# A change to a kernel

A Trainium2 kernel in raw Bass. Each change is traced through the code before it is run; then its result is given, and at the end why.

## The inputs

From the reference program:

~~~python
kernel_name = 'mk_gnn_preln_d4_gnn_r16_3c1c4b'
~~~

The reference program's inputs, by name, type and shape:

~~~text
x: float32 [3125, 128]
src: int32 [100000]
dst: int32 [100000]
edge_type_16: int32 [100000]
edge_weight: float32 [100000]
L0_gnn_W1: float32 [128, 128]
L0_gnn_a_src1: float32 [4, 32]
L0_gnn_a_dst1: float32 [4, 32]
L0_gnn_b1: float32 [128]
L0_gnn_W2: float32 [128, 128]
L0_gnn_a_src2: float32 [4, 32]
L0_gnn_a_dst2: float32 [4, 32]
L0_gnn_b2: float32 [128]
L1_gnn_weights: float32 [4, 128, 128]
L2_gnn_Wself1: float32 [128, 128]
L2_gnn_Wneigh1: float32 [128, 128]
L2_gnn_b1: float32 [128]
L2_gnn_Wself2: float32 [128, 128]
L2_gnn_Wneigh2: float32 [128, 128]
L2_gnn_b2: float32 [128]
L2_gnn_Wself3: float32 [128, 128]
L2_gnn_Wneigh3: float32 [128, 128]
L2_gnn_b3: float32 [128]
L2_gnn_Wskip1: float32 [128, 128]
L2_gnn_Wskip2: float32 [128, 128]
L2_gnn_g1: float32 [128]
L2_gnn_beta1: float32 [128]
L2_gnn_g2: float32 [128]
L2_gnn_beta2: float32 [128]
L2_gnn_g3: float32 [128]
L2_gnn_beta3: float32 [128]
L2_gnn_a1: float32 []
L2_gnn_a2: float32 []
L2_gnn_a3: float32 []
L3_gnn_edge_emb_W: float32 [16, 32]
L3_gnn_msg_W: float32 [128, 160]
L3_gnn_msg_b: float32 [128]
L3_gnn_upd_W: float32 [128, 128]
L3_gnn_upd_b: float32 [128]
L3_gnn_ln_g: float32 [128]
L3_gnn_ln_b: float32 [128]
~~~

## The kernel

This version passes the check below. Parts that the changes do not touch are left out, as marked.

~~~python
from contextlib import ExitStack
import concourse.bass as bass
from concourse import mybir
F32 = mybir.dt.float32
BF16 = mybir.dt.bfloat16
I32 = mybir.dt.int32
ALU = mybir.AluOpType
ACT = mybir.ActivationFunctionType
AX = mybir.AxisListType
N = 3125
D = 128
E = 100000
# ... lines 13 to 18 left out
TP = 128
NT = 25
# ... lines 21 to 30 left out
EC = 784
EL = E - (TP - 1) * EC
GB = 14
JUNK = GB * TP
NCH = 808
ROUNDS = 144
GA, GB2, GH = 4, 6, 3
NA, NB = GA * ROUNDS, GB2 * ROUNDS
MC = NCH - NA
RW2 = NB + MC
PAIR = GA + GB2
RING = 3
GATHERED = 6
# ... lines 44 to 48 left out
assert (NA + 2 * NB) % TP == 0 and NCH >= EC + NT - 1 and NB * TP >= MC * TP + NT * NT * (TP - 1) and ROUNDS % GATHERED == 0 and GATHERED % RING == 0
assert TS * NT == N and 0 < XL <= TL <= TP and 0 < EL <= EC and EC % (2 * GB) == 0 and NT == 1 + 3 * 7 + 3
# ... lines 51 to 97 left out
def steps(eng, g, body, order=None, ordered=0):
    for i in range(2):
        body(i, i, True)
    turns(eng, 1, EC // g // 2, 2, body, order, 2 * ordered)
# ... lines 102 to 133 left out
def graph_layers(nc, x, src, dst, etype, eweight, W1, as1, ad1, b1, W2, as2, ad2, b2, LW,
# ... lines 135 to 137 left out
    with ExitStack() as ctx:
# ... lines 139 to 141 left out
        def S(name):
            if name not in sems:
                sems[name] = ctx.enter_context(nc.semaphore(name))
            return sems[name]
# ... lines 146 to 153 left out
        turned_d = nc.dram_tensor("types_and_sources", [NA + 2 * NB, TP], BF16).ap()
        part_d = nc.dram_tensor("paired_edges", [TP * RW2, 2], I32).ap()
# ... lines 156 to 169 left out
        edges = sb("edges", [TP, 3, EC], I32)
# ... lines 171 to 211 left out
        ecp = EC + 2 * GB
# ... lines 213 to 235 left out
        rec = wrec[:, :].bitcast(I32).rearrange("p (c k) -> p c k", k=2)
# ... lines 237 to 246 left out
        bucket, mark, count, place = (fm[0:TP, 8 * NP + k * EC:8 * NP + (k + 1) * EC] for k in range(4))
        NMf = NM[:, :, :].rearrange("p t n -> p (t n)")
        edge_words = edges[:, :, :].rearrange("p k c -> p (k c)")
        code, place2, spare = (edge_words[:, k * MC:(k + 1) * MC].bitcast(F32) for k in range(3))
        place2_i = edge_words[:, 0:MC]
        spare_i = edge_words[:, 2 * MC:3 * MC]
        in_p0 = NP // (MC // 2)
        marks = [(P0[:, k * (MC // 2):(k + 1) * (MC // 2)] if k < in_p0 else
                  edge_words[:, 3 * MC + (k - in_p0) * (MC // 2):3 * MC + (k - in_p0 + 1) * (MC // 2)]).bitcast(BF16) for k in range(NT)]
        tile_row = tiles[0:TP, 3 * NP:3 * NP + MC]
        tile_mask = tiles[0:TP, 3 * NP + MC:3 * NP + 2 * MC]
        row_upto = tiles[0:COPIES, 3 * NP + 2 * MC:3 * NP + 2 * MC + COPIES]
        column_count, column_base = (den[0:COPIES, k * MC:(k + 1) * MC] for k in range(2))
        base_parts = edge_words[0:COPIES, 2 * MC:2 * MC + MC // 2].bitcast(BF16)
        ranked = den[:, 0:MC]
# ... lines 262 to 275 left out
        TURNED = NA + 2 * NB
# ... lines 277 to 292 left out
        assert RING * ring_words <= 10176 and GATHERED * GA * TP <= NP and RING * (GA // 2 + 2 * GH) * TP <= NP and 3 * MC + (NT - in_p0) * (MC // 2) <= 3 * EC
        assert PAIR * ROUNDS <= 3 * EC and 2 * NB <= NP and RING * GB2 * TP <= NP and OFFSETS == GA + 4 * GH
        LN = [(X, Sf, Df, Df), (X, P2, P3, P3), (X, P2, P3, P3), (P1, P2, P3, P3), (P1, P2, P3, P3),
# ... lines 296 to 338 left out
        for n, _ in loads:
# ... lines 340 to 349 left out
        def bank_summed(eng, k, b):
            if b < CH - 1:
                eng.wait_ge(S("agg_bank"), (CH - 1) * k + b + 1)
            else:
                eng.wait_ge(S("tile_free"), NT * (k + 1) + 3)
        block = ctx.enter_context(nc.Block())
        @block.sync
        def _(sp):
# ... lines 358 to 367 left out
            sp.dma_start(part_d.rearrange("(p c) k -> p (c k)", p=TP), Dinv[:, 0:2 * RW2].bitcast(I32)).then_inc(S("records_cleared"), 16)
            def stream(matrix, k):
                def body(t, s, turn):
                    sp.wait_ge(S("tile_free"), t + (NT * k + 1))
# ... lines 372 to 478 left out
            def load_types(i):
                sp.dma_start(type_rows[i % RING], turned_d[i * GA:(i + 1) * GA, :].rearrange("c p -> (c p)").unsqueeze(0)
                             .to_broadcast([TYPE_ROWS, GA * TP])).then_inc(S(f"types_in{i % RING}"), 16)
                sp.dma_start(pair_rows[i % RING], turned_d[NA:, :].rearrange("(k c) p -> k c p", k=2)[:, i * GB2:(i + 1) * GB2, :].rearrange("k c p -> k (c p)").unsqueeze(0)
# ... lines 483 to 493 left out
                sp.wait_ge(S("hots_made"), i - RING + 1)
                load_types(i)
            for g in range(NG):
                sp.wait_ge(S("out_copied"), g + 1)
                t = tiles_of(g)
                n = TP if t.stop < NT else XL
                sp.dma_start(out[t.start * TP:(t.stop - 1) * TP + n, :].rearrange("(t p) n -> p t n", p=n),
                             NM[0:n, t.start:t.stop, :]).then_inc(S("out_written"), 16)
            sp.wait_ge(S("out_written"), 16 * NG)
        @block.gpsimd
        def _(pool):
            o = Order(pool, S("pool_order"))
            for k, pad in enumerate((NP - 1, NP - 1, 0)):
                o(nc.gpsimd.memset(edges[96:TP, k, EL:], pad))
            o(nc.gpsimd.memset(wF[96:TP, EL:EC], 0.0))
            pool.nop().then_inc(S("fills_made"), 1)
            o(nc.gpsimd.memset(Dinv, 0.0))
            pool.nop().then_inc(S("fills_made"), 1)
            o(nc.gpsimd.memset(ones_m, 1.0))
            o(nc.gpsimd.memset(mean_m, 1.0 / D))
            o(nc.gpsimd.memset(s1[:, :], 0.0))
            o(nc.gpsimd.memset(d1[:, :], 0.0))
            o(nc.gpsimd.memset(smax[:, :, :], 0.0))
            for m in (ident, block_m):
                o(nc.gpsimd.memset(m, 0.0))
            o(nc.gpsimd.memset(X[:, N:NP], 0.0))
            o(nc.gpsimd.memset(ws[:, :, :, :], 1.0))
            o(nc.gpsimd.memset(ws[:, :, :, 4:6], 0.0))
            o(nc.gpsimd.memset(col("eps5"), 1e-5))
            o(nc.gpsimd.memset(col("absent"), ABSENT))
            o(nc.gpsimd.memset(zeros, 0.0))
            o(nc.gpsimd.memset(NM[TL:TP, NT - 1, :], 0.0))
            o(nc.gpsimd.memset(upto[:, :], 1.0))
            o(nc.gpsimd.affine_select(out=ident, in_=ident, compare_op=ALU.not_equal, fill=1.0,
                                      base=0, pattern=[[-1, 128]], channel_multiplier=1))
            o(nc.gpsimd.affine_select(out=upto[:, :], in_=upto[:, :], compare_op=ALU.is_ge, fill=0.0, base=0,
                                      pattern=[[1, TP]], channel_multiplier=-1))
            o(nc.gpsimd.tensor_copy(upto_b[:, :], upto[:, :]))
            o(nc.gpsimd.memset(ones_b[:, :], 1.0))
            for h in range(HEADS):
                r = slice(HC * h, HC * (h + 1))
                o(nc.gpsimd.memset(block_m[r, r], 1.0))
            o(nc.gpsimd.iota(junk_i[:, 0:GB], pattern=[[TP, GB]], base=NP * NP, channel_multiplier=1))
            pool.nop().then_inc(S("fills_made"), 1)
            pool.wait_ge(S("edges_cleared"), 16 * (2 * NT + 1))
            def scatter(i, s, first):
                pool.wait_ge(S("edge_targets"), i + 1)
                follows = not (first and s == 0)
                if follows:
                    pool.wait_ge(S("counts_added"), i * (16 * GB - 16))
                pool.nop(nofuse=True)
                for a in range(GB):
                    if a == GB - 1 and follows:
                        pool.wait_ge(S("border_added"), i * 16)
                        pool.nop(nofuse=True)
                    nc.gpsimd.indirect_dma_start(
                        out=edge_d, out_offset=bass.IndirectOffsetOnAxis(ap=idx[:, s, a:a + 1], axis=0),
                        in_=pay[:, s, a, :], in_offset=None, bounds_check=NP * NP + JUNK - 1,
                        compute_op=ALU.add).then_inc(S("border_added" if a == GB - 1 else "counts_added"), 16)
            steps(pool, GB, scatter)
            pool.wait_ge(S("counts_added"), 16 * (EC - EC // GB))
            pool.wait_ge(S("border_added"), 16 * (EC // GB))
            pool.nop().then_inc(S("count_done"), 1)
            pool.wait_ge(S("records_cleared"), 32)
            pool.wait_ge(S("places_made"), 1)
            def sort_edges(i, s, first):
                if not first:
                    pool.wait_ge(S(f"records_sorted{s}"), i * (8 * GB) - 8 * GB * s)
                    pool.nop(nofuse=True)
                o(nc.gpsimd.tensor_copy(place_slot[:, s, :], dstI[:, group(i, GB)]))
                o(nc.gpsimd.tensor_copy(rec_slot[:, s, :, :], edges[:, 0:3:2, group(i, GB)].rearrange("p k c -> p c k")))
                pool.nop(nofuse=True)
                for a in range(GB):
                    nc.gpsimd.indirect_dma_start(
                        out=rec_d, out_offset=bass.IndirectOffsetOnAxis(ap=place_slot[:, s, a:a + 1], axis=0),
                        in_=rec_slot[:, s, a, :], in_offset=None, bounds_check=TP * NCH - 1).then_inc(S(f"records_sorted{s}"), 16)
            steps(pool, GB, sort_edges, o, 2)
            for s in range(2):
                pool.wait_ge(S(f"records_sorted{s}"), 8 * EC)
            pool.wait_ge(S("attended"), 2 * CH)
# ... lines 574 to 588 stand in the diff
            pool.nop(nofuse=True)
            nc.gpsimd.dma_start(P1[:, 0:2 * NB].bitcast(I32),
                                part_d.rearrange("(p c) k -> p c k", p=TP)[:, 0:NB, :].rearrange("p c k -> p (c k)")).then_inc(S("records_loaded"), 16)
            pool.wait_ge(S("table_out"), 16 * CH)
            pool.nop(nofuse=True)
            for i in range(ROUNDS):
                if i >= GATHERED:
                    pool.wait_ge(S("scattered"), i - GATHERED + 2)
                    pool.nop(nofuse=True)
                for a in range(GA):
                    nc.gpsimd.indirect_dma_start(
                        out=msg[i % GATHERED][:, a, :], out_offset=None, in_=table_d,
                        in_offset=bass.IndirectOffsetOnAxis(ap=rec[:, i * GA + a, 0:1], axis=0)).then_inc(S(f"gathered{i % GATHERED}"), 16)
        @block.tensor
        def _(pe):
            pe.nop().then_inc(S("tile_free"), 3)
            pe.nop().then_inc(S("hp_free"), 3)
            def mm(out_ap, lhsT, rhs, start=True, stop=True):
                return nc.tensor.matmul(out_ap, lhsT, rhs, start=start, stop=stop)
            def product(terms, ready, done, by_chunk=None):
                for sem, v in ready:
                    pe.wait_ge(S(sem), v)
                for b in range(CH):
                    if by_chunk:
                        pe.wait_ge(S(by_chunk[0]), by_chunk[1] + b + 1)
                    for j, (w, a) in enumerate(terms):
                        last = mm(big[:, b, :], w, chunk(a, b), j == 0, j == len(terms) - 1)
                    last.then_inc(S(done), 1)
            def layer_norm(k, between=None):
                product([(mean_m, LN[k][0])], [], "ln_mean", ("ln_in", CH * LN_AT[k]))
                if between:
                    between()
                product([(mean_m, LN[k][3])], [], "ln_var", ("ln_square", CH * LN_AT[k]))
            def to_node_major(a, ready, strided=False):
                for sem, v in ready:
                    pe.wait_ge(S(sem), v)
                for t in range(NT):
                    n = TS if strided else rows_of(t)
                    nodes = slice(t, N, NT) if strided else slice(t * TP, t * TP + n)
                    last = nc.tensor.transpose(bigT[0:n, t, :], a[:, nodes], ident)
                last.then_inc(S("turned"), 1)
            def to_feature_major(ready):
                for sem, v in ready:
                    pe.wait_ge(S(sem), v)
                for t in range(NT):
                    n = TP if t < NT - 1 else XL
                    last = nc.tensor.transpose(BIG[:, t // 4, (t % 4) * TP:(t % 4) * TP + n], NM[0:n, t, :], ident[0:n, 0:n])
                last.then_inc(S("fm_turned"), 1)
            def key_rows(i, s, e, before=None):
                pe.wait_ge(S(e.loaded), i + 1)
                for a in range(e.g):
                    if a == 12 and not (isinstance(i, int) and i < 2):
                        pe.wait_ge(S(e.targets), i - 1 if isinstance(i, int) else before * 1)
                    last = nc.tensor.transpose(turned_keys[s][:, a, :],
                                               ks[:, s, a:a + 1].to_broadcast([TP, TP]), ident[0:TP, 0:TP])
                last.then_inc(S(e.rows), 1)
            def count_equal(i, s, first, e):
                pe.wait_ge(S(e.eq_done), i * e.per + e.per)
                if not first:
                    pe.wait_ge(S(e.copied), i - 1)
                    pe.wait_ge(S(e.targets), i - 1)
                for a in range(e.g):
                    mm(counted[s][:, a:a + 1], e.eqd[s][:, e.diagonal_slot[a], :], e.ones)
            def sum_values(i, s, e, value, width):
                pe.wait_ge(S(e.carried), i + 1 if isinstance(i, int) else i * 1 + 1)
                for a in range(e.g):
                    for b in range(a + 1):
                        mm(summed[s][:, a * width:(a + 1) * width], e.columns(s, b, a, a + 1), value(b), b == 0, False)
                    last = mm(summed[s][:, a * width:(a + 1) * width], e.border_eq[s][:, a, :],
                              carry[:, s, :, :].rearrange("p k c -> p (k c)"), False, True)
                last.then_inc(S(e.summed), 1)
            def edge_results_read(e):
                n = EC // e.g
                pe.wait_ge(S(e.targets), n)
                pe.wait_ge(S(e.copied), n)
                pe.wait_ge(S(e.eq_done), e.per * (n + 1))
            def turn_group(k, g):
                pe.wait_ge(S("part_ready"), CH * k + (min(4 * TP * (g + 1), NP) - 1) // CW + 1)
                if k or g:
                    pe.wait_ge(S("group_copied"), NG * k + g)
# ... lines 669 to 678 left out
            def count_columns():
                pe.wait_ge(S("spare_inputs_made"), 1)
                for i in range(NT):
                    last = mm(SM[0:COPIES, 0:MC], marker(i), marks[i], i == 0, i == NT - 1)
# ... lines 683 to 689 left out
            def rank_round(t, b):
# ... lines 691 to 695 left out
                mm(SM[:, 0:MC], upto_b[:, :], marks[i], True, False)
                mm(SM[:, 0:MC], picked[:, i, 0:1].to_broadcast([COPIES, TP]), base_parts, False, True).then_inc(S("spare_results_made"), 1)
# ... lines 698 to 705 left out
            def aggregate(k):
                turn_group(k, 0)
                for t in range(NT):
# ... lines 709 to 727 left out
                    last.then_inc(S("tile_free"), 1)
# ... lines 729 to 965 left out
        def _(act):
# ... lines 967 to 969 left out
            def copy_nm(others=0, strided=False):
# ... lines 971 to 977 left out
                act.nop().then_inc(S("nm_ready"), 1)
# ... lines 979 to 994 left out
            def copy_group(k, g):
                act.wait_ge(S("group_turned"), NG * k + g + 1)
                if k:
                    act.wait_ge(S("tile_free"), 3 + NT * (k - 1) + tiles_of(g).stop)
# ... lines 999 to 1001 left out
            act.nop().then_inc(S("exp_e"), 2)
            act.wait_ge(S("fills_made"), 1)
            for part in EDGE_ROWS:
                n = EC if part.stop < TP else EL
                rng = slice(part.start * EC, part.start * EC + (part.stop - part.start) * n)
# ... lines 1007 to 1025 left out
            for layer in range(2):
# ... lines 1027 to 1077 left out
                act.nop().then_inc(S("ones_placed"), 1)
# ... lines 1079 to 1136 left out
            def copy_parameters():
# ... lines 1138 to 1146 left out
                act.nop().then_inc(S("w_copied"), 1)
# ... lines 1148 to 1220 left out
        def _(dve):
            v = nc.vector
            o = Order(dve, S("dve_order"))
            dve.nop().then_inc(S("w_made"), 4)
            def signal(name):
                dve.nop().then_inc(S(name), 1)
# ... lines 1227 to 1232 left out
            def layer_norm(k, relu_to=None, between=None):
                src_arr, cen, dev, _ = LN[k]
# ... lines 1235 to 1262 left out
            dve.nop().then_inc(S("ln_in"), CH)
# ... lines 1264 to 1308 left out
            def junk_steps(g, junk, key):
                for a in range(g):
                    cut = slice(a, EC, g)
                    o(v.tensor_scalar(junk[:, cut], key[:, cut], -1.0, junk_f[:, a:a + 1], ALU.mult, ALU.add))
            mark_i = mark.bitcast(I32)
            def count_buckets():
# ... lines 1315 to 1330 left out
                number, tile = (fm[0:1, 8 * NP + EC + k * NCH:8 * NP + EC + (k + 1) * NCH] for k in range(2))
# ... lines 1332 to 1339 left out
            def rank_bucket(turn):
                which = bass.ds(turn, 1)
                o(v.tensor_scalar(mark, bucket, lane_row[:, which], None, ALU.is_equal))
                o(v.tensor_tensor_scan(count, ones_m[:, 0:1].to_broadcast([TP, EC]), mark, prefix[:, which], ALU.mult, ALU.add))
# ... lines 1344 to 1353 left out
            o(v.memset(keyF[:, EC:], -2.0))
            o(v.memset(wF[:, EC:], 0.0))
            o(v.tensor_copy(keyF[:, 0:EC], dstI))
            o(v.scalar_tensor_tensor(keyF[:, 0:EC], srcI, float(NP), keyF[:, 0:EC], ALU.mult, ALU.add))
# ... lines 1358 to 1368 left out
            for layer in range(2):
# ... lines 1370 to 1382 left out
                if layer == 0:
                    body = edge_steps(build_s)
                    turns(dve, 1, 1 + NT, 2, body, o, 2 * 11 + 4, rank_bucket)
                    turns(dve, 1 + NT, EC // GB // 2, 2, body, o, 2 * 11)
                    place_edges()
                    dve.wait_ge(S("params"), 16 * n_loads)
                    dve.wait_ge(S("edge_keys"), EC // GB + 2)
                    dve.wait_ge(S("edge_values"), EC // GB + 2)
# ... lines 1391 to 1502 left out
            def column_tiles():
# ... lines 1504 to 1512 left out
                o(v.tensor_scalar(col("junk_id"), col("lane_id"), float((NB - NA) * TP), None, ALU.add))
                one = ones_m[:, 0:1].to_broadcast([TP, MC])
                o(v.tensor_tensor_scan(tile_mask, one, one, float(NA - 1), ALU.mult, ALU.add))
# ... lines 1516 to 1518 left out
            def mark_sources():
                dve.wait_ge(S("records_loaded"), 16)
                o(v.tensor_scalar(spare_i, rec[:, NA:NCH, 0], 7, None, ALU.logical_shift_right))
                o(v.tensor_scalar(code, spare_i, 1.0, None, ALU.add))
                o(v.tensor_scalar(spare, rec[:, NA:NCH, 1], 0.0, None, ALU.is_gt))
# ... lines 1524 to 1528 left out
                o(v.scalar_tensor_tensor(rec[:, NA:NCH, 1], tile_row, float(TYPE_STEP * TYPES), rec[:, NA:NCH, 1], ALU.mult, ALU.add))
# ... lines 1530 to 1532 left out
                o(v.tensor_copy(column_count, SM[0:COPIES, 0:MC]))
                signal("spare_results_read")
            def pair_bases():
                mask, tile = tile_mask[0:COPIES], tile_row[0:COPIES]
                one = ones_m[0:COPIES, 0:1]
                o(v.tensor_tensor_scan(column_base, one.to_broadcast([COPIES, MC]), column_count, 0.0, ALU.mult, ALU.add))
# ... lines 1539 to 1567 left out
            def place_pairs():
                for i in range(NT):
                    dve.wait_ge(S("spare_results_made"), i + 3)
                    v.scalar_tensor_tensor(ranked, code, float(i + 1), SM[:, 0:MC], ALU.is_equal, ALU.mult).then_inc(S("spare_results_read"), 1)
# ... lines 1572 to 1576 left out
                o(v.scalar_tensor_tensor(place2_i, place2_i, float(RW2), spare_i, ALU.mult, ALU.add))
# ... lines 1578 to 1622 left out
            def split_records():
                dve.wait_ge(S("records_loaded"), 32)
                def stage(r):
# ... lines 1626 to 1630 left out
                    for at, n, records, ops in ((0, NA, rec[:, 0:NA, 1], (TYPE_BITS, TYPES - 1, ALU.logical_shift_right, ALU.bitwise_and)),
                                                (NA, NB, part[:, :, 1], (TYPE_BITS, TYPES - 1, ALU.logical_shift_right, ALU.bitwise_and)),
                                                (NA + NB, NB, part[:, :, 0], (TP - 1, None, ALU.bitwise_and))):
# ... lines 1634 to 1645 left out
                for ahead, records, n in ((0, rec[:, 0:NA, 1], GA), (GA, part[:, :, 1], GB2)):
# ... lines 1647 to 1716 left out
            o(v.tensor_copy(at[:, 1:ROUNDS + 1, 6:6 + GA], tile_at[:, 0:NA].rearrange("p (i j) -> p i j", j=GA)))
# ... lines 1718 to 1788 left out
~~~

## The check

Each version is built for the chip and then run in the instruction-level simulator with its race detector on. The run must end, and the outputs must be finite and agree with the reference within bounds. A version can fail by a data race, a semaphore race, a deadlock, NaN or inf, wrong values, a read of memory that it has not written, or a refusal by the build. The simulator fills memory that was never written with NaN and refuses most reads of bytes that still belong to an earlier tile. The race detector takes semaphore waits and drains, with what follows from them, as order. Queue order serves between TensorE's matmuls and transposes, except in the row-tile case below; on another engine it does not order a compute instruction's write after an earlier compute instruction's read, whatever the distance. It also counts as data races, when nothing orders them, two engines on one PSUM bank and 32-partition quadrant, reads included; two matmuls from different row tiles of one tiling mode into one bank and quadrant; and two Pool instructions in which different Q7 cores both read or both write the same 16 partitions, the cores being counted from each operand's start partition. A wait on an engine's compute instruction covers its earlier compute instructions. Most reads of SBUF or PSUM bytes last written under another tensor's name are refused, padding included.

## Change 1, to the kernel above

~~~diff
--- before.py
+++ after.py
@@ -574,15 +574,14 @@
             pool.nop(nofuse=True)
             nc.gpsimd.dma_start(wrec[:, :].bitcast(I32), rec_d.rearrange("(p c) k -> p (c k)", p=TP)).then_inc(S("records_loaded"), 16)
             pool.wait_ge(S("places_made"), 2)
-            c = 0
-            for n in range(72):
-                pool.wait_ge(S("tile_free"), NT * (n // 24 + 2) + n % 24 + 4)
-                pool.nop(nofuse=True)
-                for _ in range(4 if n < MC - 3 * 72 else 3):
+            for g in range(MC // 4):
+                if g >= 4:
+                    pool.wait_ge(S(f"records_sorted{g % 2}"), 8 * EC + 16 * 4 * (g // 2 - 1))
+                    pool.nop(nofuse=True)
+                for c in range(4 * g, 4 * g + 4):
                     nc.gpsimd.indirect_dma_start(
                         out=part_d, out_offset=bass.IndirectOffsetOnAxis(ap=place2_i[:, c:c + 1], axis=0),
-                        in_=rec[:, NA + c, :], in_offset=None, bounds_check=TP * RW2 - 1).then_inc(S(f"records_sorted{c % 2}"), 16)
-                    c += 1
+                        in_=rec[:, NA + c, :], in_offset=None, bounds_check=TP * RW2 - 1).then_inc(S(f"records_sorted{g % 2}"), 16)
             for s in range(2):
                 pool.wait_ge(S(f"records_sorted{s}"), 8 * EC + 16 * MC // 2)
             pool.wait_ge(S("lanczos_out"), CH)
~~~

### Trace

1. The diff has one hunk, in the Pool block between the `rec_d` load and the final wait on `records_sorted`.
   - The counter `c = 0` and the loop of 72 turns go, with their wait on `tile_free` and its `pool.nop(nofuse=True)`.
   - A loop of `MC // 4` groups comes in, four scatters each, with `c` from `4 * g` to `4 * g + 3`.
   - From `g >= 4` each group waits on `records_sorted{g % 2}` at `8 * EC + 16 * 4 * (g // 2 - 1)`, then a nop.
   - The increment moves from `records_sorted{c % 2}` to `records_sorted{g % 2}`. The scatter's operands are unchanged: `part_d`, `place2_i[:, c:c + 1]`, `rec[:, NA + c, :]`.

2. Sizes. `NA = 4 * 144 = 576`, `NB = 6 * 144 = 864`, `MC = 808 - 576 = 232`, `RW2 = 864 + 232 = 1096`. The old loop made 16 turns of four and 56 of three, so 64 + 168 = 232 scatters. The new one makes 58 groups of four, also 232, and `c` covers 0 to 231. The last record column is `NA + 231 = 807`, inside `rec`'s 808. Every column is still scattered exactly once.

3. Does the closing wait still match? It asks `8 * EC + 16 * MC // 2` = 6272 + 1856 = 8128 on each semaphore. Even groups are 0, 2, …, 56, which is 29, and odd groups are also 29. Each parity gives 29 * 4 * 16 = 1856. Both semaphores reach 8128 exactly, so the final wait takes every increment and cannot hang.

4. Starting value. `steps(pool, GB, sort_edges, o, 2)` is followed by `pool.wait_ge(S(f"records_sorted{s}"), 8 * EC)` for both `s`. There are 784 / 14 = 56 steps, 28 on each slot, and 28 * 14 * 16 = 6272 = `8 * EC`. So both semaphores stand at 6272 with nothing outstanding when the changed loop begins.

5. Does removing the `tile_free` waits remove a data dependency? The scatter reads `place2_i` and `rec`, and writes `part_d`.
   - The places are covered by `pool.wait_ge(S("places_made"), 2)`, which stays.
   - The clearing DMA into `part_d` increments `records_cleared`, and `pool.wait_ge(S("records_cleared"), 32)` is earlier on Pool.
   - The later load into `P1[:, 0:2 * NB]` still sits behind the total wait and `lanczos_out`.
   - The signal of the second `places_made` is on a line left out. The old first scatter needed that signal too, and the old `tile_free` wait came from TensorE rather than from the vector code that makes the places. The printed lines give no memory that only the removed wait protected.

6. Can the new waits deadlock? At `g = 4` the target is 6272 + 64 * 1 = 6336, and groups 0 and 2 have been issued, for up to 6400. At `g = 30` it is 6272 + 64 * 14 = 7168, with fifteen even groups issued, up to 7232. At `g = 57` it is 6272 + 64 * 27 = 8000, with 28 odd groups issued, up to 8064. Each target is at most what has been issued, so no wait is for ever.

7. The same numbers raise a different question: is each target tied to particular increments? At `g = 4`, semaphore 0 has eight scatters behind it: four from group 0 and four from group 2. They can all be in flight together, because no wait stands before groups 0 to 3. The wait asks for 64 of the possible 128. Any mix can supply it, such as three scatters of group 0 and one of group 2, or partial counts of several.

8. Might queue order on Pool make group 0 finish first? The Trainium skill, page "DMA: Bandwidth & Descriptors", states that an indirect DMA from Pool runs on SDMA engines that finish independently, that nothing orders DMAs across the 16 engines, and that with two DMAs in flight on one semaphore a wait for the first one's count can pass on increments of the later one. Its advice is one semaphore per in-flight slot. Issue order therefore does not fix which increments reach 6336.

9. Does an earlier wait order group 2 after group 0? The code before group 2 is `if g >= 4:`, false for `g = 2`, so no. Groups 1 and 3 are on the other semaphore. Splitting by parity separates even from odd groups, but two groups of one parity are always outstanding at a wait. At `g = 6` the target is 6400 with groups 0, 2 and 4 issued, up to 6464: the wait at `g = 4` guaranteed only 64 of these from unidentified increments. The margin of one group persists to `g = 57`, where it is 8064 against 8000.

10. Comparison with the surrounding waits. In `sort_edges`, `i = 2`, `s = 0` waits 2 * 112 = 224, exactly the 14 scatters issued on that slot. In `scatter`, `i = 1` waits 208 on `counts_added`, exactly the 13 issued. Those targets equal everything issued on the semaphore, so all increments are needed. The new target is one group short of everything issued, which is a different kind of wait.

11. Does it matter that the wait guards no buffer reuse? `rec` and `place2_i` are not overwritten between groups and the final wait is total, so wrong values do not follow from it. It merely limits outstanding scatters. The check, however, fails a wait that different increments can meet, whatever data follows it. The harmless purpose does not close the suspicion.

12. Remaining checks. Operand shapes, bounds check and dtype are as before. The nop with `nofuse=True` still follows each wait in the loop. No memory is added. The 232 scatters to `part_d` had no mutual ordering before either, and the new waits add no conflicting access.

13. Weighing. Counts, totals, bounds and data dependencies hold; no hang is visible. The fault is the partial wait on a semaphore shared by two in-flight groups, first met at `g = 4` and present on every schedule. The forecast is a semaphore race on `records_sorted0`.

Verdict before the run: it fails with a semaphore race (chance of passing: 10 in 100).

### Result

The version failed with a semaphore race.

~~~text
SemaphoreRace: Pool (I-3165) waits for semaphore $159 records_sorted0 >= 6336, which can be met by Pool (I-3118) (incremented it to 6288), Pool (I-3121) (incremented it to 6304), Pool (I-3124) (incremented it to 6320), Pool (I-3127) (incremented it to 6336) and also by Pool (I-3142) (incremented it to 6352), Pool (I-3145) (incremented it to 6368), Pool (I-3148) (incremented it to 6384), Pool (I-3151) (incremented it to 6400): on hardware the wait may pass after either.
~~~

## Trying a fix

Steps 7 and 9 found this fault. At `g = 4` the wait for 6336 on `records_sorted0` counts 64 above 6272; I-3118 to I-3127 (group 0) or I-3142 to I-3151 (group 2) can supply them. Each wait must count every increment already issued on its semaphore.

~~~diff
--- before.py
+++ after.py
@@ -576,6 +576,6 @@
             pool.wait_ge(S("places_made"), 2)
             for g in range(MC // 4):
-                if g >= 4:
-                    pool.wait_ge(S(f"records_sorted{g % 2}"), 8 * EC + 16 * 4 * (g // 2 - 1))
+                if g >= 2:
+                    pool.wait_ge(S(f"records_sorted{g % 2}"), 8 * EC + 16 * 4 * (g // 2))
                     pool.nop(nofuse=True)
                 for c in range(4 * g, 4 * g + 4):
~~~

Before group `g`, exactly `g // 2` groups of its parity are issued, 64 counts each, so every counted increment is required and later ones follow the wait. At `g = 2` the target is 6336 and at `g = 57` it is 8064, both fully issued, and the total stays 8128. Two groups may be outstanding instead of four. The remaining risk is an order on left-out lines that only the removed `tile_free` waits gave; that seems small. Chance of passing: 88 in 100.

The patched version passed the check.

The run confirms that the patch cures the fault for the check; it was not run on a chip. It gives up an overlap: at most two groups are outstanding instead of the four the change aimed at. The cause's "must count every increment already issued" is too strong: an uncounted increment ordered after the counted ones is also safe. The forecast's doubt about left-out lines did not come true in the check.

## Why change 1 failed

Where DMAs in flight have to supply the count, a wait is safe from another DMA's increment that it does not count only if that increment is ordered after the wait or after the counted ones. The Trainium skill's page "DMA: Bandwidth & Descriptors" gives the ground: a DMA runs on SDMA engines that finish independently, so with two DMAs in flight on one semaphore a wait for the first one's count can pass on increments of the later one. Before the change no wait in this loop was on `records_sorted`; the pace came from `tile_free`, and the closing wait took the full total.

On a chip the wait can likewise pass early, but it guards no buffer reuse in the printed lines: `place2_i` and `rec` are only read, and the closing wait takes the full 8128. Only the limit on outstanding scatters would loosen; whether that could harm a run is not run.

The trace in hindsight. The trace's forecast was right, by the right cause. Steps 7 to 9 decided it, and step 10 set it against the exact targets of the neighbouring loops. The numbers 6336, 6400, 7168, 7232, 8000, 8064 and 8128 recount correctly.

Step 5 rested on left-out lines for the second `places_made`; the patched version, which also lacks the `tile_free` waits, settles that doubt for the checker. Step 6's finding of no deadlock was not reached by the failing run, but the closing total of 8128 is the same in the patched version, whose run ended.

To carry over. When a change throttles DMAs by partial counts on a reused semaphore, compare each wait's target with everything already issued on that semaphore at that point; a target one group short can be met by the later group, unless that group is ordered after the counted one.
